# A change to a kernel

A Trainium2 kernel in raw Bass. Each change is traced through the code before it is run; then its result is given, and at the end why.

## The inputs

From the reference program:

~~~python
kernel_name = 'mk_dlrm_tower_d1_rec_r8_5c25bf'
~~~

The reference program's inputs, by name, type and shape:

~~~text
dense_ctx: float32 [1024, 16]
ids: int32 [1024, 39]
tbl_0: float32 [12500, 16]
tbl_1: float32 [1250, 16]
tbl_2: float32 [1000, 16]
tbl_3: float32 [12500, 16]
tbl_4: float32 [12500, 16]
tbl_5: float32 [12500, 16]
tbl_6: float32 [125000, 16]
tbl_7: float32 [125000, 16]
tbl_8: float32 [125000, 16]
tbl_9: float32 [125000, 16]
tbl_10: float32 [1250, 16]
tbl_11: float32 [125000, 16]
tbl_12: float32 [1000, 16]
tbl_13: float32 [1000, 16]
tbl_14: float32 [125000, 16]
tbl_15: float32 [1000, 16]
tbl_16: float32 [1250, 16]
tbl_17: float32 [125000, 16]
tbl_18: float32 [12500, 16]
tbl_19: float32 [12500, 16]
tbl_20: float32 [1000, 16]
tbl_21: float32 [1000, 16]
tbl_22: float32 [125000, 16]
tbl_23: float32 [1250, 16]
tbl_24: float32 [1000, 16]
tbl_25: float32 [1250, 16]
tbl_26: float32 [1250, 16]
tbl_27: float32 [125000, 16]
tbl_28: float32 [12500, 16]
tbl_29: float32 [1250, 16]
tbl_30: float32 [125000, 16]
tbl_31: float32 [1000, 16]
tbl_32: float32 [12500, 16]
tbl_33: float32 [1000, 16]
tbl_34: float32 [1000, 16]
tbl_35: float32 [12500, 16]
tbl_36: float32 [125000, 16]
tbl_37: float32 [1250, 16]
tbl_38: float32 [1250, 16]
W_top1: float32 [400, 512]
b_top1: float32 [512]
W_top2: float32 [512, 256]
b_top2: float32 [256]
W_top3: float32 [256, 1]
L0_rec_f0: float32 [1521, 128]
L0_rec_f1: float32 [4992, 128]
L0_rec_f2: float32 [4992, 128]
~~~

## The kernel

This version passes the check below. Parts that the changes do not touch are left out, as marked.

~~~python
from contextlib import ExitStack
import numpy as np
import concourse.bass as bass
from concourse import mybir
F32 = mybir.dt.float32
F32R = mybir.dt.float32r
U32 = mybir.dt.uint32
ALU = mybir.AluOpType
ACT = mybir.ActivationFunctionType
AX_X = mybir.AxisListType.X
P = 128
B, F, D, G = 1024, 39, 16, 128
H1, H2 = 512, 256
DENSE = 16
TB = P // D
TILES = 4
GCOLS = TILES * P
BATCH = P
GROUPS = BATCH * D // GCOLS
STEPS = GROUPS * TILES
NBATCH = B // BATCH
NGROUP = GROUPS * NBATCH
SHIFTS = F // 2 + 1
SPT = P // F
KT = -(-SHIFTS // SPT)
KR = SPT * F
FX = F + 1
CYCLIC = KR + KT - 1
FB = 4
BANKS = -(-F // FB)
RING = 5
ACT_BANKS = (0, 3, 5, 7)
NA = len(ACT_BANKS)
DVE_BANKS = tuple(q for q in range(BANKS) if q not in ACT_BANKS)
MACS = sum(min(FB, F - FB * q) for q in DVE_BANKS)
CHAINS = 2
TERMS = NA * FB
W1_CHUNKS = 3
S3_BANK, X1_BANK, MISC_BANK = 5, 6, 7
SPLIT = (0, 1, 2)
NS = len(SPLIT)
CIN1_ORDER = (0, 1, 3, 4, 5, 6, 2)
FIRST_AT, FIRST_BANK = (0, 0), 4
PRODUCTS = ((0, 1), (0, 3), (0, 5), (0, 7), (0, 9), (1, 1), (1, 3))
SCALARS = (1, 0)
S3_AT = 5
HIGHS = ((0, 2), (0, 4), (0, 7))
POOL_LOWS = {0: (0, 1), 1: (2,)}
# ... lines 49 to 51 left out
L1_BANKS = ((6, 0, 1, 2), (3, 4, 0, 1))
L2_BANKS = ((6, 2), (3, 4))
L3_BANKS = (5, 2)
GATHERED, SUMMED = 8, 10
TURNS = ((9, 7), (10, 0), (10, 4), (10, 8))
TREE = (8, 4, 2)
def layout_constants():
    mask = (np.arange(P)[:, None] // D == np.arange(TB)[None, :]).astype(np.float32)
    return mask, np.eye(P, dtype=np.float32)
def pair_rows():
    k, i, f = np.ogrid[:KT, :SPT, :F]
    g, h = (f - KT * i) % F, (f + k) % F
    apart = KT * i + k + 0 * f
    return g * F + h, h * F + g, apart
def cin_tower(nc, dense_ctx, ids, tables, w_top1, b_top1, w_top2, b_top2, w_top3,
              w0_pair, w0_mirror, f1, f2, c_mask, c_eye, out):
    with ExitStack() as ctx:
        def sb(name, shape, dt=F32):
            return ctx.enter_context(nc.sbuf_tensor(name, shape, dt))
        def sem(name):
            return ctx.enter_context(nc.semaphore(name))
        w1_high = sb("w1_high", [P, F * G], F32R)
        w1_low = sb("w1_low", [P, F * G], F32R)
        w2 = sb("w2", [P, F, G])
        w0 = sb("w0", [KR, KT, G])
        w0_high = sb("w0_high", [KR, NS, G], F32R)
        w0_low = sb("w0_low", [KR, NS, G], F32R)
        mask = sb("mask", [P, TB])
        eye = sb("eye", [P, P])
        ids_now = sb("ids_now", [P, F], U32)
        x0_in = sb("x0_in", [P, F, D])
        x0_cols = sb("x0_cols", [CYCLIC, BATCH * D])
        x0_first = sb("x0_first", [KR, 2, GCOLS])
        prods = sb("prods", [P, KT, GCOLS])
# ... lines 86 to 89 left out
        x0_scal = sb("x0_scal", [P, 2, TILES, F])
        x0_diag = sb("x0_diag", [P, 2, TILES, TB, FX])
# ... lines 92 to 97 left out
        wt1 = sb("wt1", [P, 3, H1])
        wt1_dense = sb("wt1_dense", [DENSE, H1])
        wt2 = sb("wt2", [P, H1 // P, H2])
        wt3 = sb("wt3", [P, H2 // P])
        bt1 = sb("bt1", [P, H1 // P])
        bt2 = sb("bt2", [P, H2 // P])
# ... lines 104 to 111 left out
        ps = ctx.enter_context(nc.psum_tensor("ps", [P, 8, 512], F32))
        s_ids = sem("ids_loaded")
        s_const = sem("constants_loaded")
        s_w1 = [sem(f"w1_loaded{c}") for c in range(W1_CHUNKS)]
        s_w0 = sem("w0_loaded")
        s_w2 = sem("w2_loaded")
        s_top = sem("mlp_weights_loaded")
        s_gather = sem("rows_gathered")
        s_ones = sem("x0_diag_cleared")
        s_zero = sem("x0_diag_zeroed")
        s_fps = sem("first_factor_in_psum")
        s_w1h = sem("w1_high_ready")
        s_w1l = sem("w1_low_ready")
        s_w0s = sem("w0_folded")
        s_w0h = sem("w0_high_ready")
        s_w0l = sem("w0_low_ready")
        s_turn = sem("x0_transposed")
        s_cols = sem("x0_cols_stored")
        s_cyc = sem("x0_cols_repeated")
        s_first = [sem(f"first_factor_moved{i}") for i in range(2)]
        s_second = [sem(f"second_factor_moved{k}") for k in range(1, KT)]
        s_prod = sem("products_ready")
# ... lines 134 to 140 left out
        s_scal = sem("scalars_stored")
# ... lines 142 to 146 left out
        s_diag = [sem(f"x0_diag_moved{i}") for i in range(2)]
# ... lines 148 to 161 left out
        POOL_PARTS = [i for parts in POOL_LOWS.values() for i in parts]
        def low_ready(gf, i):
            return s_plow, (gf - 1) * len(POOL_PARTS) + POOL_PARTS.index(i) + 1
# ... lines 165 to 168 left out
        def banks_before(kind, n):
            t, q = divmod(n, BANKS)
            return t * len(kind) + sum(1 for k in kind if k < q)
# ... lines 172 to 184 left out
        block = ctx.enter_context(nc.Block())
        @block.sync
        def _(sp):
            sp.dma_start(ids_now[:, :], ids[0:BATCH, :].bitcast(U32)).then_inc(s_ids, 16)
            sp.dma_start(w0_a.rearrange("r (k m) -> r k m", m=G), w0_pair.rearrange("k r m -> r k m")) \
                .then_inc(s_w0, 16)
            sp.dma_start(w0_b.rearrange("r (k m) -> r k m", m=G), w0_mirror.rearrange("k r m -> r k m")) \
# ... lines 192 to 194 left out
            for c in range(W1_CHUNKS):
                sp.dma_start(w1_raw[:, c * n * G:(c + 1) * n * G].rearrange("p (f m) -> p f m", m=G),
                             f1_v[:, c * n:(c + 1) * n, :]).then_inc(s_w1[c], 16)
            sp.dma_start(w2[:, :, :], f2.rearrange("(f g) m -> g f m", g=G)).then_inc(s_w2, 16)
            def load_ids(bt):
                sp.wait_ge(s_gather, bt * (16 * F))
                sp.dma_start(ids_now[:, :], ids[bass.ds(bt * BATCH, BATCH), :].bitcast(U32)) \
                    .then_inc(s_ids, 16)
            def repeat(cols, n):
                for i in range(1, SPT + 1):
                    rows = min(F, CYCLIC - i * F)
                    sp.dma_start(x0_cols[i * F:i * F + rows, cols], x0_cols[0:rows, cols]).then_inc(s_cyc, 16)
                sp.wait_ge(s_cyc, n * (16 * SPT))
            def move_first(j):
                at = j % GROUPS * GCOLS
                for i in range(SPT):
                    row = -KT * i % F
                    sp.dma_start(x0_first[i * F:(i + 1) * F, j % 2, :], x0_cols[row:row + F, at:at + GCOLS]) \
                        .then_inc(s_first[j % 2], 16)
            def move_diag(gf, j):
                sp.wait_ge(s_scal, gf + 1)
                sp.wait_ge(s_s3, gf * TILES - TILES + CREDIT_S3)
                for b in range(TB):
                    rows = slice(b * D, (b + 1) * D)
                    sp.dma_start(x0_diag[rows, j % 2, :, b, 0:F], x0_scal[rows, j % 2, :, :]) \
                        .then_inc(s_diag[j % 2], 16)
            def move(gf, j):
                if j > 0:
                    sp.wait_ge(s_x1, gf)
                if j % GROUPS == 0:
                    move_first(j)
                at = j % GROUPS * GCOLS
                for k in range(1, KT):
                    sp.dma_start(prods[0:KR, k, :], x0_cols[k:k + KR, at:at + GCOLS]).then_inc(s_second[k - 1], 16)
                if j == 0:
                    sp.wait_ge(s_cols, 4)
                    repeat(slice(GCOLS, BATCH * D), 2)
                if j % GROUPS < GROUPS - 1:
                    move_first(j + 1)
            load_ids(1)
            sp.wait_ge(s_cols, 1)
            repeat(slice(0, GCOLS), 1)
            move(0, 0)
            sp.wait_ge(s_ones, 1)
            sp.wait_ge(s_scal, 1)
            for b in range(TB):
                rows = slice(b * D, (b + 1) * D)
                sp.dma_start(x0_diag[rows, 0, :, b, 0:F], x0_scal[rows, 0, :, :]).then_inc(s_diag[0], 16)
            with sp.Fori(0, NBATCH - 2) as bt:
                for j in range(1, GROUPS):
                    move(bt * GROUPS + j, j)
                    move_diag(bt * GROUPS + j, j)
                load_ids(bt + 2)
                sp.wait_ge(s_cols, bt * 4 + 8)
                repeat(slice(0, BATCH * D), bt + 3)
                move(bt * GROUPS + GROUPS, GROUPS)
                move_diag(bt * GROUPS + GROUPS, GROUPS)
            for gf in range((NBATCH - 2) * GROUPS + 1, NGROUP):
                if gf % GROUPS == 0:
                    sp.wait_ge(s_cols, 4 * NBATCH)
                    repeat(slice(0, BATCH * D), NBATCH + 1)
                move(gf, gf % GROUPS or GROUPS)
                move_diag(gf, gf % GROUPS or GROUPS)
            for h in range(2):
                sp.wait_ge(s_oute, h + 1)
                sp.dma_start(out.rearrange("b o -> o b")[:, h * 512:(h + 1) * 512],
                             y_row[:, h * 512:(h + 1) * 512]).then_inc(s_done, 16)
            sp.wait_ge(s_done, 32)
        @block.gpsimd
        def _(pool):
            pool.sem_inc(s_x2, CREDIT_X2)
            def gather(f):
                pool.indirect_dma_start(
                    out=x0_in[:, f, :], out_offset=None, in_=tables[f],
                    in_offset=bass.IndirectOffsetOnAxis(ap=ids_now[:, f:f + 1], axis=0),
                ).then_inc(s_gather, 16)
            def prologue():
                pool.wait_ge(s_ids, 16)
                for f in range(F):
                    gather(f)
            def add_up(bt, u, front=True):
                gf = bt * GROUPS + u // TILES + 1
                if front:
                    for i in POOL_LOWS.get(u % TILES, ()):
                        split_low(pool, gf, i)
                t = terms[:, u % 2]
                pool.wait_ge(s_ya, bt * (STEPS * NA) + NA * (u + 1) + CREDIT_A)
                pool.wait_ge(s_mac, bt * (STEPS * MACS) + MACS * (u + 1) + CREDIT_MAC)
                for i, n in enumerate(TREE):
                    if i:
                        pool.wait_ge(s_tree, bt * (STEPS * len(TREE)) + len(TREE) * u + i)
                    nc.gpsimd.tensor_tensor(t[:, 0:n], t[:, 0:n], t[:, n:2 * n], ALU.add).then_inc(s_tree, 1)
                pool.wait_ge(s_tree, bt * (STEPS * len(TREE)) + len(TREE) * (u + 1))
                pool.wait_ge(s_s3, bt * STEPS + u - 1 + CREDIT_S3)
                nc.gpsimd.tensor_tensor(x2[:, u % 2], t[:, 0], t[:, 1], ALU.add).then_inc(s_x2, 1)
            def share(done, n, steps):
                left = F - done
                return range(done + left * n // steps, done + left * (n + 1) // steps)
            prologue()
            pool.wait_ge(s_ids, 2 * 16)
            pool.wait_ge(s_turn, 4)
            ahead = 12
            for f in range(ahead):
                gather(f)
            for u in range(SUMMED):
                if u < GATHERED:
                    for f in share(ahead, u, GATHERED):
                        gather(f)
                add_up(0, u)
            with pool.Fori(0, NBATCH - 2) as bt:
                pool.wait_ge(s_ids, (bt + 3) * 16)
                pool.wait_ge(s_turn, bt * 4 + 8)
                add_up(bt, SUMMED)
                for n in range(1, STEPS):
                    if n <= GATHERED + STEPS - SUMMED:
                        for f in share(0, n - 1, GATHERED + STEPS - SUMMED):
                            gather(f)
                    add_up(bt, SUMMED + n)
            for u in range(SUMMED, 2 * STEPS):
                add_up(NBATCH - 2, u, u < 2 * STEPS - TILES)
        @block.tensor
        def _(pe):
            pe.sem_inc(s_s3, CREDIT_S3)
            def may_turn(bt, r):
                if r == 0:
                    pe.wait_ge(s_gather, bt * (16 * F) + 2 * (16 * F))
                    pe.wait_ge(s_scal, bt * GROUPS + GROUPS)
                else:
                    pe.wait_ge(s_cols, (bt + 1) * 4 + r)
            def turn(r, bank):
                for i in range(4):
                    mm = nc.tensor.transpose(ps[0:F, bank, i * P:(i + 1) * P],
                                             x0_in[:, :, 4 * r + i], eye[:, :])
                mm.then_inc(s_turn, 1)
            def turn_scalars(gf, j):
                pe.wait_ge(s_const, 16 * 2)
                pe.wait_ge(s_scal, gf)
                if j == GROUPS:
                    pe.wait_ge(s_cols, gf + 4)
                for t in range(TILES):
                    at = (j % GROUPS * TILES + t) * P
                    mm = nc.tensor.transpose(ps[:, MISC_BANK, t * F:(t + 1) * F],
                                             x0_cols[0:F, at:at + P], eye[0:F, 0:F])
                mm.then_inc(s_st, 1)
            def cin1(gf, k, first=False):
                order = range(KT) if first else CIN1_ORDER
                if k == order[0] and not first:
                    pe.wait_ge(s_prod, (gf + 1) * KT)
                if k in SPLIT and not first:
                    i = SPLIT.index(k)
                    pe.wait_ge(*low_ready(gf, i))
                    passes = ((w0_high[:, i, :], prods_high[:, i, :]), (w0_low[:, i, :], prods_high[:, i, :]),
                              (w0_high[:, i, :], prods_low[:, i, :]))
                else:
                    if first:
                        pe.wait_ge(s_prod, k + 1)
                    passes = ((w0[:, k, :], prods[0:KR, k, :]),)
                for n, (w, x) in enumerate(passes):
                    mm = nc.tensor.matmul(ps[:, X1_BANK, :], w, x, start=(k == order[0] and n == 0),
                                          stop=(k == order[-1] and n == len(passes) - 1))
                if k == order[-1]:
                    mm.then_inc(s_x1, 1)
            def cin2(bt, u, q, turn_next):
                n = BANKS * u + q
                old = n - RING
                if old % BANKS in ACT_BANKS:
                    pe.wait_ge(s_ya, bt * (STEPS * NA) + banks_before(ACT_BANKS, old + 1) + CREDIT_A)
                else:
                    pe.wait_ge(s_mac, bt * (STEPS * MACS) + macs_before(old + 1) + CREDIT_MAC)
                if u % TILES == 0 and q == 0:
                    pe.wait_ge(s_x1h, bt * GROUPS + u // TILES + 1)
                    pe.wait_ge(s_x1l, bt * GROUPS + u // TILES + 1)
                par, at = u // TILES % 2, u % TILES * P
                width = min(FB, F - FB * q) * G
                y = ps[:, n % RING, 0:width]
                high = w1_high[:, q * FB * G:q * FB * G + width]
                low = w1_low[:, q * FB * G:q * FB * G + width]
                nc.tensor.matmul(y, x1_high[:, par, at:at + P], high, start=True, stop=False)
                nc.tensor.matmul(y, x1_high[:, par, at:at + P], low, start=False, stop=False)
                if turn_next:
                    may_turn(bt, TURNS.index((u, q)))
                nc.tensor.matmul(y, x1_low[:, par, at:at + P], high, start=False, stop=True) \
                    .then_inc(s_y, 1)
            def sum_s3(bt, u):
                pe.wait_ge(s_x2, bt * STEPS + u - 1 + CREDIT_X2)
                j, t = divmod(u - 2, TILES)
                if t == 0:
                    pe.wait_ge(s_diag[j % 2], (bt * (GROUPS // 2) + j // 2 + 1) * (16 * TB))
                pe.wait_ge(s_s3e, bt * STEPS + u - 2 + CREDIT_S3E)
                nc.tensor.matmul(ps[:, S3_BANK, 0:TB * FX], x2[:, u % 2, :],
                                 x0_diag[:, j % 2, t].rearrange("p b f -> p (b f)"),
                                 start=True, stop=True).then_inc(s_s3, 1)
            def cin3(bt, lo, hi, scalars=NGROUP):
                if lo == 0:
                    pe.wait_ge(s_s3e, bt * STEPS + STEPS + CREDIT_S3E)
                    pe.wait_ge(s_scal, scalars)
                for f in range(lo, hi):
                    mm = nc.tensor.matmul(ps[:, MISC_BANK, 0:BATCH], w2[:, f, :], s3[:, f, :],
                                          start=(f == 0), stop=(f == F - 1))
                if hi == F:
                    mm.then_inc(s_l3, 1)
            def prologue():
                pe.wait_ge(s_const, 16 * 2)
                pe.wait_ge(s_top, 16 * 7)
                for c in range(NBATCH // 4):
                    for i in range(4):
                        mm = nc.tensor.transpose(ps[0:DENSE, c, i * P:(i + 1) * P],
                                                 dense_rows[:, 4 * c + i, :], eye[:, :])
                    mm.then_inc(s_den, 1)
                pe.wait_ge(s_dene, NBATCH // 4)
                pe.wait_ge(s_gather, 16 * F)
                for r in range(4):
                    turn(r, r)
                pe.wait_ge(s_cols, 1)
                turn_scalars(0, 0)
                pe.wait_ge(s_w0s, 1)
                for k in range(KT):
                    cin1(0, k, True)
                pe.wait_ge(s_w0h, NS)
                pe.wait_ge(s_w0l, NS)
                pe.wait_ge(s_w1h, W1_CHUNKS)
                pe.wait_ge(s_w1l, W1_CHUNKS)
                pe.wait_ge(s_cols, 4)
                pe.wait_ge(s_w2, 16)
            def step(bt, u, last):
                tile, j = u % TILES, u // TILES + 1
                front = not (last and j == GROUPS)
                gf = bt * GROUPS + j
                for q in range(BANKS):
                    turns = not last and (u, q) in TURNS
                    if (tile, q) == SCALARS and j == 2:
                        pe.wait_ge(s_r, bt * 2 + CREDIT_R)
                    cin2(bt, u, q, turns)
                    if q == S3_AT and u >= 2:
                        sum_s3(bt, u)
                    if turns:
                        turn(TURNS.index((u, q)), MISC_BANK)
                    if front and (tile, q) == SCALARS:
                        turn_scalars(gf, j)
                    if front and (tile, q) in CIN1:
                        n = CIN1.index((tile, q))
                        if n == KT - 1 and j == GROUPS - 1 and not last:
                            pe.wait_ge(s_cols, bt * 4 + 8)
                        cin1(gf, CIN1_ORDER[n])
                    if u == STEPS + 1 and q in CIN3:
                        part = CIN3.index(q)
                        cin3(bt, F * part // len(CIN3), F * (part + 1) // len(CIN3), gf + 1)
            def layer1(h):
                cols = slice(h * 512, (h + 1) * 512)
                terms1 = [(wt1_dense, dense_t)] + [(wt1[:, k, :], x) for k, x in enumerate((r1, r2, r3))]
                for c, bank in enumerate(L1_BANKS[h]):
                    if h == 0 and bank < RING:
                        pe.wait_ge(s_ya, NBATCH * STEPS * NA + CREDIT_A)
                        pe.wait_ge(s_mac, NBATCH * STEPS * MACS + CREDIT_MAC)
                    for k, (w, x) in enumerate(terms1):
                        mm = nc.tensor.matmul(ps[:, bank, :], w[:, c * P:(c + 1) * P], x[:, cols],
                                              start=(k == 0), stop=(k == len(terms1) - 1))
                    mm.then_inc(s_h1, 1)
            def layer2(h):
                for c, bank in enumerate(L2_BANKS[h]):
                    for k in range(H1 // P):
                        if c == 0:
                            pe.wait_ge(s_h1e, 4 * h + k + 1)
                        mm = nc.tensor.matmul(ps[:, bank, :], wt2[:, k, c * P:(c + 1) * P],
                                              h1[:, h, k, :], start=(k == 0), stop=(k == H1 // P - 1))
                    mm.then_inc(s_h2, 1)
            def layer3(h):
                for k in range(H2 // P):
                    pe.wait_ge(s_h2e, 2 * h + k + 1)
                    mm = nc.tensor.matmul(ps[0:1, L3_BANKS[h], :], wt3[:, k:k + 1], h2[:, h, k, :],
                                          start=(k == 0), stop=(k == H2 // P - 1))
                mm.then_inc(s_out, 1)
            def tail(bt):
                sum_s3(bt, STEPS)
                pe.wait_ge(s_r1, NGROUP)
                layer1(0)
                sum_s3(bt, STEPS + 1)
                layer2(0)
                cin3(bt, 0, F)
                layer3(0)
                pe.wait_ge(s_r, 2 * NBATCH + CREDIT_R)
                layer1(1)
                layer2(1)
                layer3(1)
            prologue_then_batches(pe, step, prologue, tail)
        @block.scalar
        def _(act):
            act.dma_start(eye[:, :], c_eye[:, :]).then_inc(s_const, 16)
            act.dma_start(mask[:, :], c_mask[:, :]).then_inc(s_const, 16)
            act.dma_start(wt1[:, :, :], w_top1[0:3 * P, :].rearrange("(k p) n -> p k n", p=P)) \
                .then_inc(s_top, 16)
            act.dma_start(wt1_dense[:, :], w_top1[3 * P:3 * P + DENSE, :]).then_inc(s_top, 16)
            act.dma_start(wt2[:, :, :], w_top2.rearrange("(k p) n -> p k n", p=P)).then_inc(s_top, 16)
            act.dma_start(wt3[:, :], w_top3[:, :]).then_inc(s_top, 16)
            act.dma_start(bt1[:, :], b_top1[:, :]).then_inc(s_top, 16)
            act.dma_start(bt2[:, :], b_top2[:, :]).then_inc(s_top, 16)
            act.dma_start(dense_rows[:, :, :], dense_ctx.rearrange("(c p) k -> p c k", p=P)) \
                .then_inc(s_top, 16)
            act.sem_inc(s_ya, CREDIT_A)
            act.sem_inc(s_s3e, CREDIT_S3E)
            act.sem_inc(s_r, CREDIT_R)
            def store_cols(bt, r):
                if r == 0:
                    for moved in s_second:
                        act.wait_ge(moved, bt * (GROUPS * 16))
                act.wait_ge(s_turn, bt * 4 + r + 1)
                nc.scalar.activation(
                    x0_cols[0:F, :].rearrange("k (b d) -> k d b", d=D)[:, 4 * r:4 * r + 4, :],
                    ps[0:F, MISC_BANK, :].rearrange("k (d b) -> k d b", d=4), ACT.Copy).then_inc(s_cols, 1)
            def store_first_cols(samples, n):
                act.wait_ge(s_turn, 4)
                nc.scalar.activation(
                    x0_cols[0:F, :].rearrange("k (b d) -> k d b", d=D)[:, :, samples],
                    ps[0:F, 0:4, :].rearrange("k r (d b) -> k (r d) b", d=4)[:, :, samples],
                    ACT.Copy).then_inc(s_cols, n)
            def store_scalars(gf, j, guard):
                act.wait_ge(s_st, gf + 1)
                if guard:
                    act.wait_ge(s_mac, gf * (TILES * MACS) - TILES * MACS + CREDIT_MAC)
                    if j > 1:
                        act.wait_ge(s_s3, gf * TILES - 2 * TILES + 1 + CREDIT_S3)
                nc.scalar.activation(x0_scal[:, j % 2, :, :],
                                     ps[:, MISC_BANK, 0:TILES * F].rearrange("p (t f) -> p t f", f=F),
                                     ACT.Copy).then_inc(s_scal, 1)
            def store_first(bt, j, bank):
                act.wait_ge(s_first[j % 2], (bt * (GROUPS // 2) + j // 2 + 1) * (16 * SPT))
                if j > 0:
                    act.wait_ge(s_r1, bt * GROUPS + j)
                nc.scalar.activation(ps[0:KR, bank, :], x0_first[:, j % 2, :], ACT.Copy).then_inc(s_fps, 1)
# ... lines 524 to 526 left out
            def store_x1(gf, j):
                act.wait_ge(s_x1, gf + 1)
                nc.scalar.activation(x1_high[:, j % 2, :], ps[:, X1_BANK, :], ACT.Copy).then_inc(s_x1h, 1)
# ... lines 530 to 542 left out
            def store_s3(bt, u):
                if u == 2:
                    act.wait_ge(s_r, bt * 2 + CREDIT_R)
                act.wait_ge(s_s3, bt * STEPS + u - 1 + CREDIT_S3)
                at = (u - 2) * TB
                nc.scalar.activation(s3[:, :, at:at + TB],
                                     ps[:, S3_BANK, 0:TB * FX].rearrange("p (b f) -> p f b", f=FX),
                                     ACT.Copy).then_inc(s_s3e, 1)
# ... lines 551 to 556 left out
            def prologue():
                act.wait_ge(s_w0s, 1)
                for i, k in enumerate(SPLIT):
                    nc.scalar.activation(w0_high[:, i, :], w0[:, k, :], ACT.Copy).then_inc(s_w0h, 1)
                n = F // W1_CHUNKS * G
                for c in range(W1_CHUNKS):
                    act.wait_ge(s_w1[c], 16)
                    nc.scalar.activation(w1_high[:, c * n:(c + 1) * n], w1_raw[:, c * n:(c + 1) * n],
                                         ACT.Copy).then_inc(s_w1h, 1)
                for c in range(NBATCH // 4):
                    act.wait_ge(s_den, c + 1)
                    nc.scalar.activation(dense_t[:, c * 512:(c + 1) * 512], ps[0:DENSE, c, :],
                                         ACT.Copy).then_inc(s_dene, 1)
                store_first_cols(slice(0, GCOLS // D), 1)
                store_scalars(0, 0, False)
                store_first_cols(slice(GCOLS // D, BATCH), 3)
                store_first(0, 0, FIRST_BANK)
                store_x1(0, 0)
            def step(bt, u, last):
                tile, j = u % TILES, u // TILES + 1
                front = not (last and j == GROUPS)
                gf = bt * GROUPS + j
                for q in range(BANKS):
                    if q in ACT_BANKS:
                        scale(bt, u, q)
                    if front and (tile, q) == FIRST_AT:
                        store_first(bt, j, X1_BANK)
                    if q == S3_AT + 1 and u >= 2:
                        store_s3(bt, u)
                    if not last and (u, q) in TURNS:
                        store_cols(bt + 1, TURNS.index((u, q)))
                    if front and (tile, q) == SCALARS:
                        store_scalars(gf, j, True)
                    if front and (tile, q) in HIGHS:
                        split_high(gf, HIGHS.index((tile, q)))
                    if front and (tile, q) == STORE_X1:
                        store_x1(gf, j)
                if u == STEPS + 1:
                    store_r(bt)
# ... lines 596 to 609 left out
            def tail(bt):
                store_s3(bt, STEPS)
                store_h1(0)
                store_s3(bt, STEPS + 1)
                store_h2(0)
                store_r(bt)
                store_y(0)
                store_h1(1)
                store_h2(1)
                store_y(1)
# ... lines 620 to 655 left out
            def prologue():
                diag = x0_diag[:, :, :, :, :].rearrange("p a t b f -> p (a t) b f")
                nc.vector.memset(diag[:, :, :, :], 0.0).then_inc(s_zero, 1)
                dve.wait_ge(s_zero, 1)
                dve.wait_ge(s_const, 16 * 2)
                nc.vector.tensor_copy(diag[:, :, :, F], mask[:, :].unsqueeze(1).to_broadcast([P, 2 * TILES, TB])) \
                    .then_inc(s_ones, 1)
                dve.wait_ge(s_w0, 32)
                nc.vector.tensor_tensor(w0[:, :, :].rearrange("r k m -> r (k m)"), w0_a, w0_b, ALU.add) \
                    .then_inc(s_w0s, 1)
                dve.wait_ge(s_w0h, NS)
                for i, k in enumerate(SPLIT):
                    nc.vector.tensor_tensor(w0_low[:, i, :], w0[:, k, :], w0_high[:, i, :].bitcast(F32),
                                            ALU.subtract).then_inc(s_w0l, 1)
                n = F // W1_CHUNKS * G
                for c in range(W1_CHUNKS):
                    dve.wait_ge(s_w1h, c + 1)
                    nc.vector.tensor_tensor(w1_low[:, c * n:(c + 1) * n], w1_raw[:, c * n:(c + 1) * n],
                                            w1_high[:, c * n:(c + 1) * n].bitcast(F32), ALU.subtract) \
                        .then_inc(s_w1l, 1)
                for k in range(KT):
                    multiply(0, 0, k, FIRST_BANK)
                split_x1(0, 0)
            def step(bt, u, last):
                tile, j = u % TILES, u // TILES + 1
                front = not (last and j == GROUPS)
                gf = bt * GROUPS + j
                for q in range(BANKS):
                    if q in DVE_BANKS:
                        mac(bt, u, q)
                    if front and (tile, q) in PRODUCTS:
                        multiply(bt, j, PRODUCTS.index((tile, q)), X1_BANK)
                    if front and (tile, q) == SPLIT_X1:
                        split_x1(gf, j)
            prologue_then_batches(dve, step, prologue, lambda bt: None)
TOP = ("W_top1", "b_top1", "W_top2", "b_top2", "W_top3")
def kernel(**inputs):
    import concourse.bacc as bacc
    from concourse.bass_utils import run_bass_kernel_spmd
    rows, mirror, apart = pair_rows()
    f0 = np.asarray(inputs["L0_rec_f0"])
    w0_pair = np.zeros((KT, SPT, F, G), f0.dtype)
    w0_mirror = np.zeros((KT, SPT, F, G), f0.dtype)
    there, mirrored = apart < SHIFTS, (apart < SHIFTS) & (apart > 0)
    w0_pair[there] = f0[rows[there]]
    w0_mirror[mirrored] = f0[mirror[mirrored]]
    c_mask, c_eye = layout_constants()
    named = {"dense_ctx": inputs["dense_ctx"], "ids": inputs["ids"]}
    named |= {f"tbl_{f}": inputs[f"tbl_{f}"] for f in range(F)}
    named |= {name: inputs[name] for name in TOP}
    for name in ("b_top1", "b_top2", "W_top3"):
        named[name] = np.asarray(inputs[name]).reshape(-1, P).T
# ... lines 708 to 712 left out
    for name, x in named.items():
        a = np.ascontiguousarray(x)
        arrays["in_" + name] = a
        ap[name] = nc.dram_tensor("in_" + name, a.shape, mybir.dt.from_np(a.dtype), kind="ExternalInput").ap()
    out = nc.dram_tensor("out_y", (B, 1), F32, kind="ExternalOutput").ap()
    cin_tower(nc, ap["dense_ctx"], ap["ids"], [ap[f"tbl_{f}"] for f in range(F)],
              *[ap[name] for name in TOP], ap["w0_pair"], ap["w0_mirror"], ap["f1"], ap["f2"],
              ap["c_mask"], ap["c_eye"], out)
    r = run_bass_kernel_spmd(nc, [arrays], core_ids=[0])
    return r.results[0]["out_y"]
~~~

## The check

Each version is built for the chip and then run in the instruction-level simulator with its race detector on. The run must end, and the outputs must be finite and agree with the reference within bounds. A version can fail by a data race, a semaphore race, a deadlock, NaN or inf, wrong values, a read of memory that it has not written, or a refusal by the build. The simulator fills memory that was never written with NaN and refuses most reads of bytes that still belong to an earlier tile.

## Change 1, to the kernel above

~~~diff
--- before.py
+++ after.py
@@ -52,19 +52,29 @@
 L1_BANKS = ((6, 0, 1, 2), (3, 4, 0, 1))
 L2_BANKS = ((6, 2), (3, 4))
 L3_BANKS = (5, 2)
-GATHERED, SUMMED = 8, 10
-TURNS = ((9, 7), (10, 0), (10, 4), (10, 8))
+SAMPLES = P // GROUPS
+FOUR = P // SAMPLES
+FETCHES = -(-F // FOUR)
+AHEAD = 3
 TREE = (8, 4, 2)
 def layout_constants():
     mask = (np.arange(P)[:, None] // D == np.arange(TB)[None, :]).astype(np.float32)
     return mask, np.eye(P, dtype=np.float32)
+def grouped_ids(ids, sizes):
+    padded = np.zeros((B, FETCHES * FOUR), ids.dtype)
+    padded[:, :F] = ids
+    base = np.zeros(FETCHES * FOUR, np.uint32)
+    base[1:F] = np.cumsum(sizes)[:F - 1]
+    grouped = padded.reshape(NBATCH, GROUPS, SAMPLES, FETCHES, FOUR).transpose(0, 4, 2, 1, 3)
+    base = np.broadcast_to(base.reshape(FETCHES, FOUR).T[:, None, None, :], (FOUR, SAMPLES, GROUPS, FETCHES))
+    return grouped.reshape(NBATCH, P, GROUPS * FETCHES), base.reshape(P, GROUPS * FETCHES)
 def pair_rows():
     k, i, f = np.ogrid[:KT, :SPT, :F]
     g, h = (f - KT * i) % F, (f + k) % F
     apart = KT * i + k + 0 * f
     return g * F + h, h * F + g, apart
-def cin_tower(nc, dense_ctx, ids, tables, w_top1, b_top1, w_top2, b_top2, w_top3,
-              w0_pair, w0_mirror, f1, f2, c_mask, c_eye, out):
+def cin_tower(nc, dense_ctx, ids, first_row, tables, w_top1, b_top1, w_top2, b_top2, w_top3,
+              w0_pair, w0_mirror, f1, f2, c_mask, c_eye, rows, out):
     with ExitStack() as ctx:
         def sb(name, shape, dt=F32):
             return ctx.enter_context(nc.sbuf_tensor(name, shape, dt))
@@ -78,8 +88,10 @@
         w0_low = sb("w0_low", [KR, NS, G], F32R)
         mask = sb("mask", [P, TB])
         eye = sb("eye", [P, P])
-        ids_now = sb("ids_now", [P, F], U32)
-        x0_in = sb("x0_in", [P, F, D])
+        ids_now = sb("ids_now", [P, GROUPS * FETCHES], U32)
+        x0_in = sb("x0_in", [P, 2, FETCHES, D])
+        ids_base = sb("ids_base", [P, GROUPS * FETCHES], U32)
+        row_at = sb("row_at", [P, GROUPS * FETCHES], U32)
         x0_cols = sb("x0_cols", [CYCLIC, BATCH * D])
         x0_first = sb("x0_first", [KR, 2, GCOLS])
         prods = sb("prods", [P, KT, GCOLS])
@@ -116,7 +128,8 @@
         s_w0 = sem("w0_loaded")
         s_w2 = sem("w2_loaded")
         s_top = sem("mlp_weights_loaded")
-        s_gather = sem("rows_gathered")
+        s_dense = sem("dense_loaded")
+        s_gather = [sem(f"rows_gathered{i}") for i in range(2)]
         s_ones = sem("x0_diag_cleared")
         s_zero = sem("x0_diag_zeroed")
         s_fps = sem("first_factor_in_psum")
@@ -125,9 +138,9 @@
         s_w0s = sem("w0_folded")
         s_w0h = sem("w0_high_ready")
         s_w0l = sem("w0_low_ready")
-        s_turn = sem("x0_transposed")
-        s_cols = sem("x0_cols_stored")
-        s_cyc = sem("x0_cols_repeated")
+        s_row = sem("rows_numbered")
+        s_load = sem("x0_cols_loaded")
+        s_put = sem("rows_put_by_table")
         s_first = [sem(f"first_factor_moved{i}") for i in range(2)]
         s_second = [sem(f"second_factor_moved{k}") for k in range(1, KT)]
         s_prod = sem("products_ready")
@@ -185,7 +198,8 @@
         block = ctx.enter_context(nc.Block())
         @block.sync
         def _(sp):
-            sp.dma_start(ids_now[:, :], ids[0:BATCH, :].bitcast(U32)).then_inc(s_ids, 16)
+            sp.dma_start(ids_now[:, :], ids[0].bitcast(U32)).then_inc(s_ids, 16)
+            sp.dma_start(ids_base[:, :], first_row[:, :]).then_inc(s_ids, 16)
             sp.dma_start(w0_a.rearrange("r (k m) -> r k m", m=G), w0_pair.rearrange("k r m -> r k m")) \
                 .then_inc(s_w0, 16)
             sp.dma_start(w0_b.rearrange("r (k m) -> r k m", m=G), w0_mirror.rearrange("k r m -> r k m")) \
@@ -195,16 +209,27 @@
             for c in range(W1_CHUNKS):
                 sp.dma_start(w1_raw[:, c * n * G:(c + 1) * n * G].rearrange("p (f m) -> p f m", m=G),
                              f1_v[:, c * n:(c + 1) * n, :]).then_inc(s_w1[c], 16)
-            sp.dma_start(w2[:, :, :], f2.rearrange("(f g) m -> g f m", g=G)).then_inc(s_w2, 16)
             def load_ids(bt):
-                sp.wait_ge(s_gather, bt * (16 * F))
-                sp.dma_start(ids_now[:, :], ids[bass.ds(bt * BATCH, BATCH), :].bitcast(U32)) \
-                    .then_inc(s_ids, 16)
-            def repeat(cols, n):
-                for i in range(1, SPT + 1):
-                    rows = min(F, CYCLIC - i * F)
-                    sp.dma_start(x0_cols[i * F:i * F + rows, cols], x0_cols[0:rows, cols]).then_inc(s_cyc, 16)
-                sp.wait_ge(s_cyc, n * (16 * SPT))
+                sp.wait_ge(s_row, bt)
+                sp.dma_start(ids_now[:, :], ids[bt].bitcast(U32)).then_inc(s_ids, 16)
+            def load_late():
+                sp.dma_start(w2[:, :, :], f2.rearrange("(f g) m -> g f m", g=G)).then_inc(s_w2, 16)
+                sp.dma_start(wt1[:, :, :], w_top1[0:3 * P, :].rearrange("(k p) n -> p k n", p=P)).then_inc(s_top, 16)
+                sp.dma_start(wt1_dense[:, :], w_top1[3 * P:3 * P + DENSE, :]).then_inc(s_top, 16)
+                sp.dma_start(wt2[:, :, :], w_top2.rearrange("(k p) n -> p k n", p=P)).then_inc(s_top, 16)
+                sp.dma_start(wt3[:, :], w_top3[:, :]).then_inc(s_top, 16)
+                sp.dma_start(bt1[:, :], b_top1[:, :]).then_inc(s_top, 16)
+                sp.dma_start(bt2[:, :], b_top2[:, :]).then_inc(s_top, 16)
+            def put(bt, j):
+                sp.wait_ge(s_gather[j % 2], (bt * (GROUPS // 2) + j // 2 + 1) * (16 * FETCHES))
+                sp.dma_start(rows[j % GROUPS].rearrange("(n p) d -> p n d", p=P), x0_in[:, j % 2, :, :]).then_inc(s_put, 16)
+            def load_cols(gf, j):
+                g = j % GROUPS
+                sp.wait_ge(s_put, gf * 16 + 16)
+                source = rows[g].rearrange("(f b) d -> f (b d)", b=SAMPLES)
+                for i in range(SPT + 1):
+                    n = min(F, CYCLIC - i * F)
+                    sp.dma_start(x0_cols[i * F:i * F + n, g * GCOLS:(g + 1) * GCOLS], source[0:n, :]).then_inc(s_load, 16)
             def move_first(j):
                 at = j % GROUPS * GCOLS
                 for i in range(SPT):
@@ -221,40 +246,48 @@
             def move(gf, j):
                 if j > 0:
                     sp.wait_ge(s_x1, gf)
-                if j % GROUPS == 0:
-                    move_first(j)
                 at = j % GROUPS * GCOLS
                 for k in range(1, KT):
                     sp.dma_start(prods[0:KR, k, :], x0_cols[k:k + KR, at:at + GCOLS]).then_inc(s_second[k - 1], 16)
-                if j == 0:
-                    sp.wait_ge(s_cols, 4)
-                    repeat(slice(GCOLS, BATCH * D), 2)
-                if j % GROUPS < GROUPS - 1:
-                    move_first(j + 1)
+            def next_cols(gf, j):
+                sp.wait_ge(s_load, gf * (16 * (SPT + 1)) + 16 * (SPT + 1))
+                move_first(j)
+            def feed(bt, j, more=True):
+                gf = bt * GROUPS + j
+                move(gf, j)
+                if more:
+                    put(bt, j + 1)
+                move_diag(gf, j)
+                if more:
+                    load_cols(gf + 1, j + 1)
+                    next_cols(gf + 1, j + 1)
             load_ids(1)
-            sp.wait_ge(s_cols, 1)
-            repeat(slice(0, GCOLS), 1)
+            put(0, 0)
+            load_cols(0, 0)
+            next_cols(0, 0)
             move(0, 0)
             sp.wait_ge(s_ones, 1)
             sp.wait_ge(s_scal, 1)
             for b in range(TB):
-                rows = slice(b * D, (b + 1) * D)
-                sp.dma_start(x0_diag[rows, 0, :, b, 0:F], x0_scal[rows, 0, :, :]).then_inc(s_diag[0], 16)
-            with sp.Fori(0, NBATCH - 2) as bt:
-                for j in range(1, GROUPS):
-                    move(bt * GROUPS + j, j)
-                    move_diag(bt * GROUPS + j, j)
-                load_ids(bt + 2)
-                sp.wait_ge(s_cols, bt * 4 + 8)
-                repeat(slice(0, BATCH * D), bt + 3)
-                move(bt * GROUPS + GROUPS, GROUPS)
-                move_diag(bt * GROUPS + GROUPS, GROUPS)
-            for gf in range((NBATCH - 2) * GROUPS + 1, NGROUP):
-                if gf % GROUPS == 0:
-                    sp.wait_ge(s_cols, 4 * NBATCH)
-                    repeat(slice(0, BATCH * D), NBATCH + 1)
-                move(gf, gf % GROUPS or GROUPS)
-                move_diag(gf, gf % GROUPS or GROUPS)
+                rows_b = slice(b * D, (b + 1) * D)
+                sp.dma_start(x0_diag[rows_b, 0, :, b, 0:F], x0_scal[rows_b, 0, :, :]).then_inc(s_diag[0], 16)
+            put(0, 1)
+            load_cols(1, 1)
+            next_cols(1, 1)
+            move(1, 1)
+            load_late()
+            put(0, 2)
+            move_diag(1, 1)
+            load_cols(2, 2)
+            next_cols(2, 2)
+            for j in range(2, GROUPS + 1):
+                feed(0, j)
+            with sp.Fori(1, NBATCH - 1) as bt:
+                load_ids(bt + 1)
+                for j in range(1, GROUPS + 1):
+                    feed(bt, j)
+            for j in range(1, GROUPS):
+                feed(NBATCH - 1, j, j < GROUPS - 1)
             for h in range(2):
                 sp.wait_ge(s_oute, h + 1)
                 sp.dma_start(out.rearrange("b o -> o b")[:, h * 512:(h + 1) * 512],
@@ -263,15 +296,23 @@
         @block.gpsimd
         def _(pool):
             pool.sem_inc(s_x2, CREDIT_X2)
-            def gather(f):
+            def number_rows():
+                pool.tensor_tensor(row_at[:, :], ids_now[:, :], ids_base[:, :], ALU.add).then_inc(s_row, 1)
+            def gather(j, n):
+                at = j % GROUPS * FETCHES + n
                 pool.indirect_dma_start(
-                    out=x0_in[:, f, :], out_offset=None, in_=tables[f],
-                    in_offset=bass.IndirectOffsetOnAxis(ap=ids_now[:, f:f + 1], axis=0),
-                ).then_inc(s_gather, 16)
+                    out=x0_in[:, j % 2, n, :], out_offset=None, in_=tables,
+                    in_offset=bass.IndirectOffsetOnAxis(ap=row_at[:, at:at + 1], axis=0),
+                ).then_inc(s_gather[j % 2], 16)
             def prologue():
-                pool.wait_ge(s_ids, 16)
-                for f in range(F):
-                    gather(f)
+                pool.wait_ge(s_ids, 32)
+                number_rows()
+                pool.wait_ge(s_row, 1)
+                for j in range(AHEAD):
+                    if j >= 2:
+                        pool.wait_ge(s_put, 16 * (j - 1))
+                    for n in range(FETCHES):
+                        gather(j, n)
             def add_up(bt, u, front=True):
                 gf = bt * GROUPS + u // TILES + 1
                 if front:
@@ -287,50 +328,35 @@
                 pool.wait_ge(s_tree, bt * (STEPS * len(TREE)) + len(TREE) * (u + 1))
                 pool.wait_ge(s_s3, bt * STEPS + u - 1 + CREDIT_S3)
                 nc.gpsimd.tensor_tensor(x2[:, u % 2], t[:, 0], t[:, 1], ALU.add).then_inc(s_x2, 1)
-            def share(done, n, steps):
-                left = F - done
-                return range(done + left * n // steps, done + left * (n + 1) // steps)
+            def gathers(u):
+                t = u % TILES
+                return range(FETCHES * t // TILES, FETCHES * (t + 1) // TILES)
             prologue()
-            pool.wait_ge(s_ids, 2 * 16)
-            pool.wait_ge(s_turn, 4)
-            ahead = 12
-            for f in range(ahead):
-                gather(f)
-            for u in range(SUMMED):
-                if u < GATHERED:
-                    for f in share(ahead, u, GATHERED):
-                        gather(f)
-                add_up(0, u)
-            with pool.Fori(0, NBATCH - 2) as bt:
-                pool.wait_ge(s_ids, (bt + 3) * 16)
-                pool.wait_ge(s_turn, bt * 4 + 8)
-                add_up(bt, SUMMED)
-                for n in range(1, STEPS):
-                    if n <= GATHERED + STEPS - SUMMED:
-                        for f in share(0, n - 1, GATHERED + STEPS - SUMMED):
-                            gather(f)
-                    add_up(bt, SUMMED + n)
-            for u in range(SUMMED, 2 * STEPS):
-                add_up(NBATCH - 2, u, u < 2 * STEPS - TILES)
+            with pool.Fori(0, NBATCH - 1) as bt:
+                for u in range(STEPS):
+                    if u == TILES:
+                        pool.wait_ge(s_ids, bt * 16 + 3 * 16)
+                        pool.wait_ge(s_gather[1], (bt * (GROUPS // 2) + GROUPS // 2) * (16 * FETCHES))
+                        number_rows()
+                        pool.wait_ge(s_row, bt + 2)
+                    if u % TILES == 0:
+                        pool.wait_ge(s_put, (bt * GROUPS + u // TILES + AHEAD - 1) * 16)
+                    add_up(bt, u)
+                    for n in gathers(u):
+                        gather(u // TILES + AHEAD, n)
+            for u in range(STEPS):
+                if u == 0:
+                    pool.wait_ge(s_put, (NBATCH * GROUPS - 2) * 16)
+                add_up(NBATCH - 1, u, u < STEPS - TILES)
+                if u < TILES:
+                    for n in gathers(u):
+                        gather(u // TILES + AHEAD, n)
         @block.tensor
         def _(pe):
             pe.sem_inc(s_s3, CREDIT_S3)
-            def may_turn(bt, r):
-                if r == 0:
-                    pe.wait_ge(s_gather, bt * (16 * F) + 2 * (16 * F))
-                    pe.wait_ge(s_scal, bt * GROUPS + GROUPS)
-                else:
-                    pe.wait_ge(s_cols, (bt + 1) * 4 + r)
-            def turn(r, bank):
-                for i in range(4):
-                    mm = nc.tensor.transpose(ps[0:F, bank, i * P:(i + 1) * P],
-                                             x0_in[:, :, 4 * r + i], eye[:, :])
-                mm.then_inc(s_turn, 1)
             def turn_scalars(gf, j):
                 pe.wait_ge(s_const, 16 * 2)
                 pe.wait_ge(s_scal, gf)
-                if j == GROUPS:
-                    pe.wait_ge(s_cols, gf + 4)
                 for t in range(TILES):
                     at = (j % GROUPS * TILES + t) * P
                     mm = nc.tensor.transpose(ps[:, MISC_BANK, t * F:(t + 1) * F],
@@ -354,7 +380,7 @@
                                           stop=(k == order[-1] and n == len(passes) - 1))
                 if k == order[-1]:
                     mm.then_inc(s_x1, 1)
-            def cin2(bt, u, q, turn_next):
+            def cin2(bt, u, q, scalars_next):
                 n = BANKS * u + q
                 old = n - RING
                 if old % BANKS in ACT_BANKS:
@@ -371,8 +397,8 @@
                 low = w1_low[:, q * FB * G:q * FB * G + width]
                 nc.tensor.matmul(y, x1_high[:, par, at:at + P], high, start=True, stop=False)
                 nc.tensor.matmul(y, x1_high[:, par, at:at + P], low, start=False, stop=False)
-                if turn_next:
-                    may_turn(bt, TURNS.index((u, q)))
+                if scalars_next:
+                    pe.wait_ge(s_load, (bt * GROUPS + u // TILES + 2) * (16 * (SPT + 1)))
                 nc.tensor.matmul(y, x1_low[:, par, at:at + P], high, start=False, stop=True) \
                     .then_inc(s_y, 1)
             def sum_s3(bt, u):
@@ -395,17 +421,14 @@
                     mm.then_inc(s_l3, 1)
             def prologue():
                 pe.wait_ge(s_const, 16 * 2)
-                pe.wait_ge(s_top, 16 * 7)
+                pe.wait_ge(s_dense, 16)
                 for c in range(NBATCH // 4):
                     for i in range(4):
                         mm = nc.tensor.transpose(ps[0:DENSE, c, i * P:(i + 1) * P],
                                                  dense_rows[:, 4 * c + i, :], eye[:, :])
                     mm.then_inc(s_den, 1)
                 pe.wait_ge(s_dene, NBATCH // 4)
-                pe.wait_ge(s_gather, 16 * F)
-                for r in range(4):
-                    turn(r, r)
-                pe.wait_ge(s_cols, 1)
+                pe.wait_ge(s_load, 16 * (SPT + 1))
                 turn_scalars(0, 0)
                 pe.wait_ge(s_w0s, 1)
                 for k in range(KT):
@@ -414,28 +437,24 @@
                 pe.wait_ge(s_w0l, NS)
                 pe.wait_ge(s_w1h, W1_CHUNKS)
                 pe.wait_ge(s_w1l, W1_CHUNKS)
-                pe.wait_ge(s_cols, 4)
-                pe.wait_ge(s_w2, 16)
             def step(bt, u, last):
                 tile, j = u % TILES, u // TILES + 1
                 front = not (last and j == GROUPS)
                 gf = bt * GROUPS + j
                 for q in range(BANKS):
-                    turns = not last and (u, q) in TURNS
+                    scalars = front and (tile, q) == SCALARS
                     if (tile, q) == SCALARS and j == 2:
                         pe.wait_ge(s_r, bt * 2 + CREDIT_R)
-                    cin2(bt, u, q, turns)
+                    cin2(bt, u, q, scalars)
                     if q == S3_AT and u >= 2:
                         sum_s3(bt, u)
-                    if turns:
-                        turn(TURNS.index((u, q)), MISC_BANK)
-                    if front and (tile, q) == SCALARS:
+                    if scalars:
                         turn_scalars(gf, j)
                     if front and (tile, q) in CIN1:
                         n = CIN1.index((tile, q))
-                        if n == KT - 1 and j == GROUPS - 1 and not last:
-                            pe.wait_ge(s_cols, bt * 4 + 8)
                         cin1(gf, CIN1_ORDER[n])
+                    if u == 1 and q == BANKS - 1:
+                        pe.wait_ge(s_w2, 16)
                     if u == STEPS + 1 and q in CIN3:
                         part = CIN3.index(q)
                         cin3(bt, F * part // len(CIN3), F * (part + 1) // len(CIN3), gf + 1)
@@ -467,6 +486,7 @@
             def tail(bt):
                 sum_s3(bt, STEPS)
                 pe.wait_ge(s_r1, NGROUP)
+                pe.wait_ge(s_top, 16 * 6)
                 layer1(0)
                 sum_s3(bt, STEPS + 1)
                 layer2(0)
@@ -481,32 +501,11 @@
         def _(act):
             act.dma_start(eye[:, :], c_eye[:, :]).then_inc(s_const, 16)
             act.dma_start(mask[:, :], c_mask[:, :]).then_inc(s_const, 16)
-            act.dma_start(wt1[:, :, :], w_top1[0:3 * P, :].rearrange("(k p) n -> p k n", p=P)) \
-                .then_inc(s_top, 16)
-            act.dma_start(wt1_dense[:, :], w_top1[3 * P:3 * P + DENSE, :]).then_inc(s_top, 16)
-            act.dma_start(wt2[:, :, :], w_top2.rearrange("(k p) n -> p k n", p=P)).then_inc(s_top, 16)
-            act.dma_start(wt3[:, :], w_top3[:, :]).then_inc(s_top, 16)
-            act.dma_start(bt1[:, :], b_top1[:, :]).then_inc(s_top, 16)
-            act.dma_start(bt2[:, :], b_top2[:, :]).then_inc(s_top, 16)
             act.dma_start(dense_rows[:, :, :], dense_ctx.rearrange("(c p) k -> p c k", p=P)) \
-                .then_inc(s_top, 16)
+                .then_inc(s_dense, 16)
             act.sem_inc(s_ya, CREDIT_A)
             act.sem_inc(s_s3e, CREDIT_S3E)
             act.sem_inc(s_r, CREDIT_R)
-            def store_cols(bt, r):
-                if r == 0:
-                    for moved in s_second:
-                        act.wait_ge(moved, bt * (GROUPS * 16))
-                act.wait_ge(s_turn, bt * 4 + r + 1)
-                nc.scalar.activation(
-                    x0_cols[0:F, :].rearrange("k (b d) -> k d b", d=D)[:, 4 * r:4 * r + 4, :],
-                    ps[0:F, MISC_BANK, :].rearrange("k (d b) -> k d b", d=4), ACT.Copy).then_inc(s_cols, 1)
-            def store_first_cols(samples, n):
-                act.wait_ge(s_turn, 4)
-                nc.scalar.activation(
-                    x0_cols[0:F, :].rearrange("k (b d) -> k d b", d=D)[:, :, samples],
-                    ps[0:F, 0:4, :].rearrange("k r (d b) -> k (r d) b", d=4)[:, :, samples],
-                    ACT.Copy).then_inc(s_cols, n)
             def store_scalars(gf, j, guard):
                 act.wait_ge(s_st, gf + 1)
                 if guard:
@@ -567,9 +566,7 @@
                     act.wait_ge(s_den, c + 1)
                     nc.scalar.activation(dense_t[:, c * 512:(c + 1) * 512], ps[0:DENSE, c, :],
                                          ACT.Copy).then_inc(s_dene, 1)
-                store_first_cols(slice(0, GCOLS // D), 1)
                 store_scalars(0, 0, False)
-                store_first_cols(slice(GCOLS // D, BATCH), 3)
                 store_first(0, 0, FIRST_BANK)
                 store_x1(0, 0)
             def step(bt, u, last):
@@ -583,8 +580,6 @@
                         store_first(bt, j, X1_BANK)
                     if q == S3_AT + 1 and u >= 2:
                         store_s3(bt, u)
-                    if not last and (u, q) in TURNS:
-                        store_cols(bt + 1, TURNS.index((u, q)))
                     if front and (tile, q) == SCALARS:
                         store_scalars(gf, j, True)
                     if front and (tile, q) in HIGHS:
@@ -700,8 +695,10 @@
     w0_pair[there] = f0[rows[there]]
     w0_mirror[mirrored] = f0[mirror[mirrored]]
     c_mask, c_eye = layout_constants()
-    named = {"dense_ctx": inputs["dense_ctx"], "ids": inputs["ids"]}
-    named |= {f"tbl_{f}": inputs[f"tbl_{f}"] for f in range(F)}
+    tables = [np.asarray(inputs[f"tbl_{f}"]) for f in range(F)]
+    ids, first_row = grouped_ids(np.asarray(inputs["ids"]), [len(t) for t in tables])
+    named = {"dense_ctx": inputs["dense_ctx"], "ids": ids, "first_row": first_row,
+             "tables": np.concatenate(tables, axis=0)}
     named |= {name: inputs[name] for name in TOP}
     for name in ("b_top1", "b_top2", "W_top3"):
         named[name] = np.asarray(inputs[name]).reshape(-1, P).T
@@ -715,8 +712,9 @@
         arrays["in_" + name] = a
         ap[name] = nc.dram_tensor("in_" + name, a.shape, mybir.dt.from_np(a.dtype), kind="ExternalInput").ap()
     out = nc.dram_tensor("out_y", (B, 1), F32, kind="ExternalOutput").ap()
-    cin_tower(nc, ap["dense_ctx"], ap["ids"], [ap[f"tbl_{f}"] for f in range(F)],
+    rows = nc.dram_tensor("x0_rows", (GROUPS, FETCHES * P, D), F32, kind="Internal").ap()
+    cin_tower(nc, ap["dense_ctx"], ap["ids"], ap["first_row"], ap["tables"],
               *[ap[name] for name in TOP], ap["w0_pair"], ap["w0_mirror"], ap["f1"], ap["f2"],
-              ap["c_mask"], ap["c_eye"], out)
+              ap["c_mask"], ap["c_eye"], rows, out)
     r = run_bass_kernel_spmd(nc, [arrays], core_ids=[0])
     return r.results[0]["out_y"]
~~~

### Trace

1. Hunks in order.
- Constants: GATHERED, SUMMED and TURNS go. SAMPLES=128//4=32, FOUR=4, FETCHES=10 and AHEAD=3 come in. `grouped_ids` is new.
- Signature: `first_row`, one `tables`, and DRAM scratch `rows`.
- SBUF: `ids_now` [128,40], `x0_in` [128,2,10,16], new `ids_base` and `row_at`.
- Semaphores: `s_dense`, `s_gather[2]`, `s_row`, `s_load`, `s_put` in; `s_turn`, `s_cols`, `s_cyc` out.
- SP: `put`, `load_cols`, `next_cols`, `feed`, `load_late`, new loops.
- Pool: `number_rows`, `gather(j, n)`, a loop over whole batches.
- PE: turns removed, `s_load` wait inside `cin2`, `s_w2` and `s_top` waits moved.
- ACT: weight loads and column stores removed.
- Host: one concatenated table, Internal DRAM tensor.

2. Layout. `transpose(0, 4, 2, 1, 3)` puts partition p=four*32+sample and column g*10+n, for feature f=4n+four. `put` writes DRAM row n*128+p = f*32+sample. `"(f b) d -> f (b d)"` with b=32 then gives feature f, columns (sample, d), which is 512 wide and matches GCOLS. Feature 39 is padding: id 0, base 0, so it fetches a valid row and source rows stop at 39. `load_cols` writes 39, 39, 39 and min(39, 123-117)=6 rows, so all 123 cyclic rows are written. Both `base` and ids index the same table order. No mismatch.

3. Is the new integer add legal and exact? `row_at`, `ids_now` and `ids_base` are all U32. The Trainium skill (GPSIMD engine) states that an add with all operands one 32-bit integer dtype is exact there. The gathers follow `pool.wait_ge(s_row, 1)` or `bt + 2`, so they see the sums. `x0_in` shrinks from 2496 to 1280 bytes per partition, so space is no concern.

4. `s_ids` and `s_row`. Two loads give 32, awaited before the first `number_rows`. `load_ids(1)` waits s_row 1, then gives 48. Pool at bt=0, u=4 waits 48. In SP's loop bt=1, `load_ids(2)` waits s_row 2 and gives 64, awaited at Pool bt=1. Last: SP bt=6 loads batch 7, s_ids=144=6*16+48. The counts agree.

5. `x0_in` reuse. The prologue gathers groups 0 and 1, then group 2 after s_put 16. Pool bt=0: u=0 waits 32, then gathers group 3 into half 1; u=4 waits 48 for group 4. bt=3, u=8: waits (12+2+2)*16=256, gathering gf 17 over gf 15. Final: 30*16=480, gathering gf 31 over gf 29. `gathers` yields 2, 3, 2, 3 = 10 fetches. Each half's next ten gathers start only after its put, so the 160-step waits cannot mix groups.

6. `put` and `load_cols`. `put(bt, 5)` waits s_gather[1] at (2bt+3)*160, the next batch's group 1. `load_cols(gf)` waits (gf+1)*16. `next_cols` waits (gf+1)*64 before the following load is issued, so no two loads share an unfinished count. The same wait covers the later rewriting of `rows[g]` after its readers.
SP coverage: direct calls handle gf 0 and 1, `feed(0, 2..4)` loads 3 to 5, the loop bt=1..6 loads 6 to 29, and the last three feeds load 30 and 31. Moves run 0 to 31 once each.

7. Can `load_cols(gf+1)` overwrite x0_cols while group gf-3 is still read? `sp.wait_ge(s_x1, gf)` follows cin1 of gf-1, which needed its products and hence both factor moves. `sp.wait_ge(s_scal, gf + 1)` follows the scalar transposes. The body of multiply is partly left out; its results are covered by s_prod, then s_x1. The x0_first half for gf+1 was last read for gf-1, also behind s_x1. Closed.

8. PE. At u=1 the wait is 2*64, for group 1. At u=17 it is (4bt+6)*64, for gf=4bt+5. In the last batch `front` drops j=4. cin3 and the scalar transposes share bank 7: cin3 waits `s_scal` up to gf+1, and the j==2 transpose waits `s_r`. Banks 0 and 1, used by dense, are released by s_dene. Banks 2 and 3 are no longer touched early. Bank 4's first factor is consumed before x1_high exists. The s_w2 wait at u=1 precedes cin3, though the driver prologue_then_batches is left out. s_top now has exactly six loads, awaited before layer1; biases are read only after it.

9. Cycle check. `put(0, 3)` needs group 3's gathers, issued through add_up(0,3). Those need only PE, ACT and DVE step 3, which use group 1's factors. `move_diag(2, 2)` needs s_s3 plus 4, reached at PE u=5 from x2 of u=3. Pool at u=8 needs s_put 64, from `put(0, 3)` behind s_x1 of 2, reached during group 1's front work. Group 4: gathers finish issuing at u=7, and its columns are needed at u=12. PE u=17 needs `load_cols(5, 5)` behind s_scal 5 (u=13) and s_s3 12 (u=13). Every dependency points backward.

10. May `number_rows` overwrite `row_at` while a gather still reads it? At u=4 the wait is `s_gather[1]` at (2bt+2)*160, covering groups 1 and 3. Group 2 reads columns 20:30 and signals `s_gather[0]`. The s_put 48 wait that would cover it comes after `number_rows`. The add_up chain for u=0..3 shows no printed dependence on put(bt, 2).
What remains is issue by the same Pool queue: group 3's gathers come after group 2's. The Trainium skill (DMA: Bandwidth & Descriptors) says all 16 engines post the SWDGE increment, and each is a strongly ordered write landing after every earlier write of that engine. So full completion of group 3 implies that group 2's writes landed, hence its offsets were consumed. On the chip this closes; a detector that tracks each DMA separately could still object.

11. Names. `rows` inside move_diag is a local slice; the SP-level loop was renamed `rows_b`, so `put` and `load_cols` see the DRAM scratch. On the host, `rows` from pair_rows is used before it is rebound. `ids[bt]` with a loop value replaces `bass.ds`; its legality depends on indexing support and is a residual build risk.

12. Weighing: layout, counts, reuse and progress all close. The riskiest access is the `row_at` rewrite, closed by the full `s_gather[1]` wait on the later same-queue gathers, with a possible race report as the main alternative. The forecast is a pass.

Verdict before the run: it passes the check (chance of passing: 66 in 100).

### Result

The version passed the check.

## Why change 1 passed

A near version failed with a semaphore race:

~~~text
SemaphoreRace: SP (I-62) waits for semaphore $109 rows_gathered >= 160, which can be met by Pool (I-507) (incremented it to 16), Pool (I-510) (incremented it to 32), Pool (I-513) (incremented it to 48), Pool (I-516) (incremented it to 64), Pool (I-519) (incremented it to 80), Pool (I-522) (incremented it to 96), Pool (I-525) (incremented it to 112), Pool (I-528) (incremented it to 128), Pool (I-531) (incremented it to 144), Pool (I-534) (incremented it to 160) and also by Pool (I-537) (incremented it to 176), Pool (I-540) (incremented it to 192), Pool (I-543) (incremented it to 208), Pool (I-546) (incremented it to 224), Pool (I-549) (incremented it to 240), Pool (I-552) (incremented it to 2 [cut]
~~~

From that version to this one (the hunks that bear on the fault; 3 others are left out):

~~~diff
--- before.py
+++ after.py
@@ -130,5 +130,5 @@
         s_top = sem("mlp_weights_loaded")
         s_dense = sem("dense_loaded")
-        s_gather = sem("rows_gathered")
+        s_gather = [sem(f"rows_gathered{i}") for i in range(2)]
         s_ones = sem("x0_diag_cleared")
         s_zero = sem("x0_diag_zeroed")
@@ -221,6 +221,6 @@
                 sp.dma_start(bt1[:, :], b_top1[:, :]).then_inc(s_top, 16)
                 sp.dma_start(bt2[:, :], b_top2[:, :]).then_inc(s_top, 16)
-            def put(gf, j):
-                sp.wait_ge(s_gather, gf * (16 * FETCHES) + 16 * FETCHES)
+            def put(bt, j):
+                sp.wait_ge(s_gather[j % 2], (bt * (GROUPS // 2) + j // 2 + 1) * (16 * FETCHES))
                 sp.dma_start(rows[j % GROUPS].rearrange("(n p) d -> p n d", p=P), x0_in[:, j % 2, :, :]).then_inc(s_put, 16)
             def load_cols(gf, j):
@@ -303,5 +304,5 @@
                     out=x0_in[:, j % 2, n, :], out_offset=None, in_=tables,
                     in_offset=bass.IndirectOffsetOnAxis(ap=row_at[:, at:at + 1], axis=0),
-                ).then_inc(s_gather, 16)
+                ).then_inc(s_gather[j % 2], 16)
             def prologue():
                 pool.wait_ge(s_ids, 32)
~~~

The weak point is the pair of gather groups in flight at once. Pool's prologue issues ten gathers for group 0 and ten for group 1 with no wait between them. In the near version all twenty raised one `s_gather`, while SP's first `put` waited for 160. The message lists I-507 to I-534 as one set that meets that wait, and I-537 onward as another. These are likely the gathers of group 0 and group 1.

The passing version raises `s_gather[j % 2]`, and `put` waits on the same parity. Group 2 returns to semaphore 0 only after `pool.wait_ge(s_put, 16 * (j - 1))`, which is 16 at j=2. That put had itself waited for 160. Group 3 returns to semaphore 1 only after `s_put` 32. Each wait can therefore be met by one set of increments only.

The message gives the rule: different increments must not be able to meet one wait. The DMA page gives the chip side: DMAs in flight that share a semaphore can fill each other's count before all data has landed. Early group 1 completions could thus release a `put` of incomplete group 0 rows. That stale read was not run on a chip.

The trace in hindsight. Step 5 decided it: it paired each half's reuse with the `s_put` waits of 32, 48, 256 and 480, all of which recount correctly, and concluded that the "160-step waits cannot mix groups".

Step 6 is false in "direct calls handle gf 0 and 1", given as load coverage. The direct calls also include `put(0, 2)` and `load_cols(2, 2)`, so they load 0, 1 and 2. Only the direct moves stop at 1.

The pass settles step 11's build doubt about `ids[bt]`, and shows that the detector did not report step 10's `row_at` rewrite. It does not settle that rewrite on a chip, which rests on the DMA page's strongly ordered increments.

Step 7 calls the body of `multiply` partly left out, but none of it is printed, only its calls; the step leaned on it unseen, as step 8 did on `prologue_then_batches`.

To carry over. When a prefetch keeps two groups of DMAs in flight and a completion wait counts only one of them, check that this wait is on a semaphore the other group does not raise, and that the next group on that semaphore is issued only after that wait has passed or after the increments that it counts.
